# A change to a kernel

A Trainium2 kernel in Tile. Each change is traced through the code before it is run; then its result is given, and at the end why.

## The inputs

The reference program's inputs, by name, type and shape:

~~~text
L0_attn_x: float32 [4, 512, 128]
L0_attn_WQ: float32 [128, 128]
L0_attn_WK: float32 [128, 128]
L0_attn_WV: float32 [128, 128]
L0_attn_WO: float32 [128, 128]
L0_ffn_Wr: float32 [128, 8]
L0_ffn_W1: float32 [8, 128, 512]
L0_ffn_b1: float32 [8, 512]
L0_ffn_W2: float32 [8, 512, 128]
L0_ffn_b2: float32 [8, 128]
L1_attn_ln1_g: float32 [128]
L1_attn_ln1_b: float32 [128]
L1_attn_Wq: float32 [128, 1024]
L1_attn_bq: float32 [1024]
L1_attn_Wk: float32 [128, 1024]
L1_attn_bk: float32 [1024]
L1_attn_Wv: float32 [128, 1024]
L1_attn_bv: float32 [1024]
L1_attn_Wg: float32 [128, 1024]
L1_attn_bg: float32 [1024]
L1_attn_decay_logit: float32 [16]
L1_attn_Wo: float32 [1024, 128]
L1_attn_bo: float32 [128]
L1_attn_ln2_g: float32 [128]
L1_attn_ln2_b: float32 [128]
L1_attn_W1: float32 [128, 512]
L1_attn_b1: float32 [512]
L1_attn_W2: float32 [512, 128]
L1_attn_b2: float32 [128]
L1_ffn_w1_w: float32 [512, 128]
L1_ffn_w1_s: float32 [512]
L1_ffn_w2_w: float32 [512, 128]
L1_ffn_w2_s: float32 [512]
L1_ffn_h1_w: float32 [512, 512]
L1_ffn_h1_s: float32 [512]
L1_ffn_h2_w: float32 [512, 512]
L1_ffn_h2_s: float32 [512]
L1_ffn_w3_w: float32 [128, 512]
L1_ffn_w3_s: float32 [128]
~~~

## The kernel

This version passes the check below.

~~~python
import math
from contextlib import ExitStack
import concourse.bass as bass
import concourse.tile as tile
from concourse import mybir
from concourse.bass import ts
from concourse.masks import make_identity
from concourse._compat import with_exitstack
F32 = mybir.dt.float32
F32R = mybir.dt.float32r
I32 = mybir.dt.int32
BF16 = mybir.dt.bfloat16
AF = mybir.ActivationFunctionType
ALU = mybir.AluOpType
AX = mybir.AxisListType
PSUM = bass.MemoryType.PSUM
DRAM = bass.MemoryType.DRAM
P = 128
D = 128
NB = 4
S = 512
TB = S // P
NT = NB * TB
EPS = 1e-5
NEG = -1e30
H0, DK, HP, NG = 16, 8, 32, 4
RS, RZ, RM = 32, 33, 35
E, F, FC = 8, 512, 4
CAP = max(1, int(NB * S * 1.25 / E))
NCC = 8
SCALE1 = 64 ** -0.5
@with_exitstack
def block_kernel(ctx: ExitStack, tc: tile.TileContext, i: dict, out: bass.AP):
    nc = tc.nc
    const = ctx.enter_context(tc.tile_pool(name="const", bufs=1))
    state = ctx.enter_context(tc.tile_pool(name="state", bufs=1))
    wpool = ctx.enter_context(tc.tile_pool(name="wpool", bufs=1))
    small = ctx.enter_context(tc.tile_pool(name="small", bufs=4))
    work = ctx.enter_context(ExitStack())
    ypool = work.enter_context(tc.tile_pool(name="ypool", bufs=2))
    att = work.enter_context(tc.tile_pool(name="att", bufs=2))
    stk = work.enter_context(tc.tile_pool(name="stk", bufs=1))
    ew = work.enter_context(tc.tile_pool(name="ew", bufs=3))
    rt = work.enter_context(tc.tile_pool(name="rt", bufs=1))
    scr = work.enter_context(tc.tile_pool(name="scr", bufs=NB, space=DRAM))
    ps_s = work.enter_context(tc.tile_pool(name="ps_s", bufs=2, space=PSUM))
    ps_o = work.enter_context(tc.tile_pool(name="ps_o", bufs=1, space=PSUM))
    ps_d = work.enter_context(tc.tile_pool(name="ps_d", bufs=2, space=PSUM))
    def mm(*args, **kwargs):
        return tc.keep_in_program_order(nc.tensor.matmul(*args, **kwargs))
    def transpose(dst, src):
        tc.keep_in_program_order(nc.tensor.transpose(dst, src, ident))
    class Turn:
        tile = ps_d.tile
    turn = Turn()
    def bank(name, tag="pt", shape=(P, S)):
        return ps_d.tile(list(shape), F32, tag=tag, name=name, bufs=2 if tag == "pt" else 1)
    def load(pool, name, src, shape, queue=nc.sync):
        t = pool.tile(shape, F32, name=f"w_{name}", tag=f"w_{name}")
        queue.dma_start(t, src)
        return t
    def blk(t, b):
        return t[:, ts(b, TB), :]
    def tiles(t):
        return t.rearrange("p (t q) -> p t q", q=P)
    xs = state.tile([P, NT, D], F32, name="xs")
    x_v = i["x"].rearrange("(n p) d -> p n d", p=P)
    nc.sync.dma_start(blk(xs, 0), blk(x_v, 0))
    wq, wk, wv, wo0 = (load(const, n, i[n], [P, D], nc.scalar) for n in ("WQ", "WK", "WV", "WO"))
    mhalf = const.tile([P, TB], F32, name="mhalf")
    nc.gpsimd.memset(mhalf, -0.5)
    ident = const.tile([P, P], F32, name="ident")
    make_identity(nc, ident)
    identb = const.tile([P, P], BF16, name="identb")
    make_identity(nc, identb)
    mask_q = const.tile([P, 2, P], BF16, name="mask_q")
    nc.gpsimd.memset(mask_q, 0.0)
    nc.gpsimd.affine_select(
        out=mask_q, in_=mask_q, compare_op=ALU.is_ge, fill=NEG, base=0,
        pattern=[[0, 2], [-1, P]], channel_multiplier=1,
    )
    def layernorm(src, dst):
        st = small.tile([P, TB, 6], F32, tag="ln_st", name="ln_st")
        mv = small.tile([P, TB, 2], F32, tag="ln_mv", name="ln_mv")
        ve = small.tile([P, TB], F32, tag="ln_ve", name="ln_ve")
        rs = small.tile([P, TB], F32, tag="ln_rs", name="ln_rs")
        for t in range(TB):
            nc.vector.bn_stats(st[:, t, :], src[:, t, :])
        for t in range(TB):
            nc.vector.bn_aggr(mv[:, t, :], st[:, t, :])
        nc.vector.tensor_scalar(ve, mv[:, :, 1], EPS, None, ALU.add)
        nc.gpsimd.tensor_tensor(rs, ve, mhalf, ALU.pow)
        for t in range(TB):
            nc.vector.tensor_scalar(
                dst[:, t, :], src[:, t, :], mv[:, t, 0:1], rs[:, t : t + 1],
                ALU.subtract, ALU.mult,
            )
    def flip(src):
        pt = turn.tile([P, TB, P], F32, tag="pt", name="pt")
        for t in range(TB):
            transpose(pt[:, t, :], src[:, t, :])
        return pt
    def flat(pt):
        return pt.rearrange("p t q -> p (t q)")
    def normed(src):
        y = ypool.tile([P, TB, D], F32, tag="y", name="y")
        layernorm(src, y)
        return y
    def turned(y, gain=None, shift=None):
        yT = ypool.tile([P, S], F32, tag="yT", name="yT", bufs=3)
        if gain is None:
            nc.scalar.copy(yT, flat(flip(y)))
        else:
            nc.scalar.activation(yT, flat(flip(y)), AF.Identity, bias=shift, scale=gain)
        return yT
    def run(stage):
        for _ in stage:
            pass
    def weave(main, side, share=1.0):
        ahead, behind = 0.0, 0.0
        for took in main:
            ahead += took
            while side is not None and behind < ahead:
                took = next(side, None)
                if took is None:
                    side = None
                else:
                    behind += took * share
        if side is not None:
            run(side)
    def chain(*stages):
        for stage in stages:
            yield from stage
    scale0 = 1.0 / math.sqrt(DK)
    qs = [stk.tile([P, 2, S], F32R, name=f"qs{g}") for g in range(NG)]
    ks = [stk.tile([P, 2, S], F32R, name=f"ks{g}") for g in range(NG)]
    vs = stk.tile([P, TB, H0, HP], F32, name="vs")
    def project(b):
        y = normed(blk(xs, b))
        yield 5.0
        yT = turned(y)
        yield 1.5
        pqk = ps_s.tile([P, 2, S], F32, tag="s", name="pqk")
        mm(pqk[:, 0, :], lhsT=wq, rhs=yT, start=True, stop=True)
        yield 0.9
        mm(pqk[:, 1, :], lhsT=wk, rhs=yT, start=True, stop=True)
        hl = att.tile([P, 2, 2, S], F32R, tag="hl", name="hl", bufs=1)
        rows = []
        for x, n in enumerate("qk"):
            nc.scalar.copy(hl[:, x, 0, :], pqk[:, x, :])
            nc.vector.tensor_tensor(hl[:, x, 1, :], pqk[:, x, :], hl[:, x, 0, :], ALU.subtract)
            d = scr.tile([P, 2, 2, S], F32, tag=f"rows_{n}", name=f"rows_{n}")
            for half in range(2):
                nc.sync.dma_start(
                    d[:, half] if n == "q" else d[:, :, half],
                    hl[:, x, half].bitcast(F32).unsqueeze(1).to_broadcast([P, 2, S]),
                )
            rows.append(d.rearrange("(n h d) a b s -> h (d a b) n s", h=2, d=DK))
        for g in range(NG):
            for dst, src in ((qs[g], rows[0]), (ks[g], rows[1])):
                for h2 in range(2):
                    nc.sync.dma_start(
                        dst[64 * h2 : 64 * h2 + RS].bitcast(F32), src[h2, :, 2 * g : 2 * g + 2]
                    )
        yield 0.9
        pv = turn.tile([P, TB, D], F32, tag="pt", name="pv")
        for t in range(TB):
            mm(pv[:, t, :], lhsT=yT[:, ts(t, P)], rhs=wv, start=True, stop=True)
        nc.vector.tensor_copy(vs[:, :, :, 0:DK], pv.rearrange("p t (h d) -> p t h d", d=DK))
        yield 1.0
    def score(rows, lhs, rhs, t, pairs, lo, hi):
        n = hi - lo
        ps = ps_s.tile([P, 2, S], F32, tag="s", name="s")
        v = ps[:, :, : len(pairs) * n].rearrange("p j (i n) -> p j i n", n=n)
        for x, pr in enumerate(pairs):
            for j in range(2):
                r = slice(64 * j, 64 * j + rows)
                mm(v[:, j, x, :], lhsT=lhs[r, pr, ts(t, P)], rhs=rhs[r, pr, lo:hi],
                   start=(x == 0), stop=False, skip_group_check=True)
        return v
    def maxima(g):
        mx = att.tile([P, TB, 2, 2], F32, tag="mx", name="mx")
        for t, pairs in ((0, (0, 1)), (1, (0, 1)), (2, (0,)), (2, (1,)), (3, (0,)), (3, (1,))):
            v = score(RZ, qs[g], ks[g], t, pairs, 0, (t + 1) * P)
            for j in range(2):
                mm(v[:, j, :, ts(t, P)], lhsT=identb, rhs=mask_q[:, : len(pairs), :],
                   start=False, stop=True, skip_group_check=True)
            nc.vector.tensor_reduce(
                mx[:, t, pairs[0] : pairs[-1] + 1, :].rearrange("p i j -> p j i"),
                v, AX.X, ALU.max, negate=True,
            )
            yield 1.0
        mh = att.tile([P, TB, 2, 2, 2], F32R, tag="mh", name="mh")
        nc.vector.tensor_copy(mh[..., 0], mx)
        nc.vector.tensor_tensor(mh[..., 1], mx, mh[..., 0], ALU.subtract)
        yield 1.0
        pm = turn.tile([8, TB, P], F32, tag="pt", name="pm")
        for t in range(TB):
            transpose(pm[:, t, :], mh[:, t].rearrange("p i j x -> p (i j x)").bitcast(F32))
        mT = att.tile([8, S], F32R, tag="mT", name="mT")
        nc.scalar.copy(mT, pm.rearrange("r t q -> r (t q)"))
        for pr in range(2):
            for j in range(2):
                h = 2 * pr + j
                nc.sync.dma_start(
                    qs[g][64 * j + RZ : 64 * j + RM, pr, :].bitcast(F32),
                    mT[2 * h : 2 * h + 2, :].bitcast(F32),
                )
        yield 0.5
    class Weights:
        def __init__(self, big):
            self.big, self.late = big, None
            self.o = att.tile([P, TB, D], F32, tag="o", name="o", bufs=1)
        def group(self, g):
            po = ps_o.tile([P, S], F32, tag="po", name="po")
            exs = {}
            def unit(t, pairs):
                ps = score(RM, ks[g], qs[g], t, pairs, t * P, S)
                nq = S - t * P
                ex = self.big.tile([P, 2, S], F32, tag="ex", name="ex", bufs=4)
                e = ex[:, :, : len(pairs) * nq].rearrange("p j (i n) -> p j i n", n=nq)
                nc.scalar.activation(e, ps, AF.Exp, scale=scale0)
                nc.gpsimd.affine_select(
                    out=e[..., 0:P], in_=e[..., 0:P], compare_op=ALU.is_ge, fill=0.0, base=0,
                    pattern=[[0, 2], [0, len(pairs)], [1, P]], channel_multiplier=-1,
                )
                for x, pr in enumerate(pairs):
                    exs[t, pr] = e[:, :, x, :]
            def values(t):
                for pr in range(2):
                    for j in range(2):
                        h = 2 * pr + j
                        mm(po[ts(h, HP), t * P :], lhsT=vs[:, t, NG * g + h, :],
                           rhs=exs[t, pr][:, j, :], start=(t == 0), stop=(t == TB - 1))
            def finish():
                values(TB - 1)
                oT = att.tile([P, S], F32, tag="oT", name="oT", bufs=1)
                nc.scalar.copy(oT, po)
                yield 1.5
                pt = flip(tiles(oT)).rearrange("p t (h r) -> p t h r", r=HP)
                rd = small.tile([P, TB, NG], F32, tag="rd", name="rd")
                nc.vector.reciprocal(rd, pt[:, :, :, DK])
                nc.vector.tensor_tensor(
                    self.o[:, :, ts(g, HP)].rearrange("p t (h d) -> p t h d", d=DK),
                    pt[:, :, :, 0:DK],
                    rd.unsqueeze(3).to_broadcast([P, TB, NG, DK]),
                    ALU.mult,
                )
                yield 0.5
            plan = ((0, (0,)), (0, (1,)), (1, (0,)), (1, (1,)), (2, (0, 1)), (3, (0, 1)))
            for u, (t, pairs) in enumerate(plan):
                unit(t, pairs)
                yield 0.5
                if u == 0 and self.late is not None:
                    yield from self.late
                if u in (2, 4, 5):
                    values({2: 0, 4: 1, 5: 2}[u])
                    yield 1.0
            self.late = finish()
        def output(self, b):
            if self.late is not None:
                yield from self.late
            yield 1.0
            ot = att.tile([P, S], F32, tag="ot", name="ot", bufs=1)
            nc.scalar.copy(ot, flat(flip(self.o)))
            yield 1.0
            pa = turn.tile([P, TB, D], F32, tag="pt", name="pa")
            for t in range(TB):
                mm(pa[:, t, :], lhsT=ot[:, ts(t, P)], rhs=wo0, start=True, stop=True)
            nc.vector.tensor_tensor(blk(xs, b), blk(xs, b), pa, ALU.add)
            yield 1.0
    yTs, wTs, wds = {}, {}, {}
    taken = rt.tile([P, 2 * E], F32, name="taken")
    def route(b):
        y = normed(blk(xs, b))
        yield 5.0
        yT = yTs[b] = turned(y)
        yield 1.0
        pl = turn.tile([P, TB, E], F32, tag="pt", name="pl")
        for t in range(TB):
            mm(pl[:, t, :], lhsT=yT[:, ts(t, P)], rhs=wr, start=True, stop=True)
        def wide(t, n=E):
            return t.unsqueeze(2).to_broadcast([P, t.shape[1], n])
        revb = rev.unsqueeze(1).to_broadcast([P, TB, E])
        m = rt.tile([P, TB], F32, name="rt_m", tag="rt_m")
        nc.vector.tensor_reduce(m, pl, AX.X, ALU.max)
        pb = rt.tile([P, TB, E], F32, name="rt_p", tag="rt_p")
        nc.vector.tensor_tensor(pb, pl, wide(m), ALU.subtract)
        nc.scalar.activation(pb, pb, AF.Exp)
        sm = rt.tile([P, TB], F32, name="rt_s", tag="rt_s")
        nc.vector.tensor_reduce(sm, pb, AX.X, ALU.add)
        nc.vector.reciprocal(sm, sm)
        nc.vector.tensor_tensor(pb, pb, wide(sm), ALU.mult)
        oh = rt.tile([P, TB, 2, E], F32, name="rt_oh", tag="rt_oh")
        tv = rt.tile([P, TB, 2], F32, name="rt_tv", tag="rt_tv")
        eq = rt.tile([P, TB, E], F32, name="rt_eq", tag="rt_eq")
        for k in range(2):
            nc.vector.tensor_reduce(tv[:, :, k], pb, AX.X, ALU.max)
            nc.vector.tensor_tensor(eq, pb, wide(tv[:, :, k]), ALU.is_equal)
            nc.vector.tensor_tensor(eq, eq, revb, ALU.mult)
            first = rt.tile([P, TB], F32, name=f"rt_first{k}", tag=f"rt_first{k}")
            nc.vector.tensor_reduce(first, eq, AX.X, ALU.max)
            nc.vector.tensor_tensor(oh[:, :, k, :], revb, wide(first), ALU.is_equal)
            if k == 0:
                nc.vector.scalar_tensor_tensor(pb, oh[:, :, k, :], -2.0, pb, ALU.mult, ALU.add)
        den = rt.tile([P, TB], F32, name="rt_den", tag="rt_den")
        nc.vector.tensor_reduce(den, tv, AX.X, ALU.add)
        nc.vector.reciprocal(den, den)
        nc.vector.tensor_tensor(tv, tv, wide(den, 2), ALU.mult)
        ohf = oh.rearrange("p n k e -> p n (k e)")
        pre = rt.tile([P, TB + 1, 2 * E], F32, name="rt_pre", tag="rt_pre")
        if b == 0:
            nc.vector.memset(taken, 0.0)
        nc.vector.memset(pre[:, 0, :], 0.0)
        for t in range(TB):
            nc.vector.tensor_tensor(pre[:, t + 1, :], pre[:, t, :], ohf[:, t, :], ALU.add)
        yield 9.0
        pr = bank("pr", shape=(P, TB + 1, 2 * E))
        mm(pr[:, 0:TB, :], lhsT=upper, rhs=ohf, start=True, stop=False)
        mm(pr[:, 0:TB, :], lhsT=ones, rhs=pre[:, 0:TB, :], start=False, stop=True)
        mm(pr[:, TB, :], lhsT=ones, rhs=pre[:, TB, :], start=True, stop=True)
        rank = rt.tile([P, TB, 2 * E], F32, name="rt_rank", tag="rt_rank")
        nc.vector.tensor_tensor(
            rank, pr[:, 0:TB, :], taken.unsqueeze(1).to_broadcast([P, TB, 2 * E]), ALU.add
        )
        nc.vector.tensor_tensor(taken, taken, pr[:, TB, :], ALU.add)
        wk2 = rt.tile([P, TB * 2, E], F32, name="rt_wk", tag="rt_wk")
        nc.vector.scalar_tensor_tensor(
            wk2.rearrange("p n e -> p (n e)"), rank.rearrange("p n k -> p (n k)"), CAP + 0.5,
            ohf.rearrange("p n k -> p (n k)"), ALU.is_le, ALU.mult,
        )
        nc.vector.tensor_tensor(wk2, wk2, wide(tv.rearrange("p n k -> p (n k)")), ALU.mult)
        w = rt.tile([P, TB, E], F32, name="rt_w", tag="rt_w")
        w4 = wk2.rearrange("p (n k) e -> p n k e", k=2)
        nc.vector.tensor_tensor(w, w4[:, :, 0, :], w4[:, :, 1, :], ALU.add)
        yield 3.0
        pw = turn.tile([E, TB, P], F32, tag="pt", name="pw")
        for t in range(TB):
            transpose(pw[:, t, :], w[:, t, :])
        wT = wTs[b] = rt.tile([E, S], F32, name="wT", tag="wT", bufs=2)
        nc.scalar.copy(wT, pw.rearrange("e t q -> e (t q)"))
        wd = wds[b] = scr.tile([E, S], F32, tag="wd", name="wd")
        nc.sync.dma_start(wd, wT)
        yield 1.0
    ews = {}
    def fetch(n):
        if n < NB * E and n not in ews:
            e = n % E
            w1 = ew.tile([P, F], F32, tag="ew1", name="ew1")
            nc.sync.dma_start(w1, i["E1"][e])
            w2 = ew.tile([P, FC, D], F32, tag="ew2", name="ew2")
            nc.sync.dma_start(w2, i["E2"][e].rearrange("(c p) d -> p c d", p=P))
            ews[n] = (w1, w2)
    def experts(b, moe):
        acc = moe.tile([P, S], F32, tag="acc", name="acc", bufs=1)
        late = None
        def second(e, hT, w2, wb):
            py = bank("py", "sum")
            for c in range(FC):
                mm(py, lhsT=w2[:, c, :], rhs=hT[c], start=(c == 0), stop=(c == FC - 1))
                yield 0.86
            yw = moe.tile([P, S], F32, tag="yw", name="yw")
            nc.vector.tensor_tensor(yw, py, wb, ALU.mult)
            nc.gpsimd.tensor_tensor(acc, acc, yw, ALU.add)
        for e in range(E):
            n = b * E + e
            fetch(n)
            w1, w2 = ews.pop(n)
            wb = moe.tile([P, S], F32, tag="wb", name="wb", bufs=3)
            nc.sync.dma_start(wb, wds[b][e : e + 1, :].to_broadcast([P, S]))
            fetch(n + 1)
            fetch(n + 2)
            hT = []
            for c in range(FC):
                ph = bank("ph")
                mm(ph, lhsT=w1[:, ts(c, P)], rhs=yTs[b], start=True, stop=True)
                h = moe.tile([P, S], F32, tag="hT", name="hT", bufs=8)
                nc.scalar.activation(h, ph, AF.Gelu, bias=mb1[:, e * FC + c : e * FC + c + 1])
                hT.append(h)
                yield 0.86
            if late is None:
                pb2 = bank("pb2")
                mm(pb2, lhsT=mb2, rhs=wTs[b], start=True, stop=True)
                nc.vector.tensor_copy(acc, pb2)
                yield 0.86
            else:
                yield from second(*late)
            late = (e, hT, w2, wb)
        yield from second(*late)
        yield 2.0
        nc.vector.tensor_tensor(blk(xs, b), blk(xs, b), flip(tiles(acc)), ALU.add)
        yield 0.5
    xins = {}
    def recurrence(b, rec):
        def channels(c):
            def proj(w):
                pp = bank("pp")
                mm(pp, lhsT=w[:, ts(c, P)], rhs=yT, start=True, stop=True)
                return pp
            def col(t):
                return t[:, c : c + 1]
            pk = proj(lk)
            yield 0.86
            k = rec.tile([P, S], F32, tag="k", name="k")
            nc.scalar.activation(k, pk, AF.Identity, bias=col(bk))
            pv = proj(lv)
            kv = rec.tile([P, S], F32, tag="kv", name="kv")
            nc.vector.scalar_tensor_tensor(kv, pv, col(bv), k, ALU.add, ALU.mult)
            st = rec.tile([P, S], F32, tag="st", name="st")
            nc.vector.tensor_tensor_scan(
                st, col(dec).to_broadcast([P, S]), kv, 0.0, ALU.mult, ALU.add
            )
            yield 0.86
            pg = proj(lg)
            g = rec.tile([P, S], F32, tag="g", name="g")
            nc.scalar.activation(g, pg, AF.Tanh, bias=col(bgh), scale=0.5)
            yield 0.86
            pq = proj(lq)
            qst = rec.tile([P, S], F32, tag="qst", name="qst")
            nc.vector.scalar_tensor_tensor(qst, pq, col(bq), st, ALU.add, ALU.mult)
            oc = rec.tile([P, S], F32, tag="oc", name="oc", bufs=3)
            nc.vector.scalar_tensor_tensor(oc, g, 1.0, qst, ALU.add, ALU.mult)
            yield 0.86
            late.append((c, oc))
        def output(c, oc):
            mm(por, lhsT=lo[:, c, :], rhs=oc, start=(c == 0), stop=(c == NCC - 1))
        xin = xins[b] = state.tile([P, TB, D], F32, tag="xin", name="xin", bufs=2)
        layernorm(blk(xs, b), xin)
        y = normed(xin)
        yield 8.0
        yT = turned(y, ln1g, ln1b)
        yield 1.0
        por = bank("por", "sum")
        late = []
        for c in range(NCC):
            yield from channels(c)
            if len(late) > 1:
                output(*late.pop(0))
                yield 0.86
        for x in late:
            yield 1.0
            output(*x)
        oT = rec.tile([P, S], F32, tag="oT1", name="oT1", bufs=1)
        nc.scalar.activation(oT, por, AF.Identity, bias=bo, scale=SCALE1 / 2)
        yield 2.0
        nc.vector.tensor_tensor(xin, xin, flip(tiles(oT)), ALU.add)
        yield 0.5
    def feed(b, ff):
        xin = xins.pop(b)
        y = normed(xin)
        yield 5.0
        hT = turned(y, ln2g, ln2b)
        yield 1.0
        f = []
        for c in range(FC):
            pf = bank("pf")
            mm(pf, lhsT=fw1[:, ts(c, P)], rhs=hT, start=True, stop=True)
            x = ff.tile([P, S], F32, tag="h", name="f", bufs=4)
            nc.scalar.activation(x, pf, AF.Gelu, bias=fb1[:, c : c + 1])
            f.append(x)
            yield 0.86
        nc.gpsimd.tensor_tensor(blk(xs, b), blk(xs, b), xin, ALU.add)
        py = bank("pff", "sum")
        for c in range(FC):
            mm(py, lhsT=fw2[:, c, :], rhs=f[c], start=(c == 0), stop=(c == FC - 1))
            yield 0.86
        fo = ff.tile([P, S], F32, tag="h", name="fo", bufs=4)
        nc.scalar.activation(fo, py, AF.Identity, bias=fb2)
        yield 2.0
        nc.vector.tensor_tensor(blk(xs, b), blk(xs, b), flip(tiles(fo)), ALU.add)
        yield 0.5
    out_v = out.rearrange("b (t p) d -> p b t d", p=P)
    def ternary(b, tern):
        def halves(src, hi, lo, c):
            nc.vector.tensor_copy(hi, src)
            eng = nc.gpsimd if c % 2 == 0 else nc.vector
            eng.tensor_tensor(lo, src, hi, ALU.subtract)
        def pair(tag, bufs):
            return [tern.tile([P, S], F32R, tag=f"{tag}{x}", name=f"{tag}{x}", bufs=bufs) for x in "hl"]
        def mm2(ps, w, xs2, start, stop):
            for n, x in enumerate(xs2):
                mm(ps, lhsT=w, rhs=x, start=start and n == 0, stop=stop and n == 1)
        y = normed(blk(xs, b))
        yield 5.0
        pt = flat(flip(y))
        yT = pair("yT", 1)
        nc.scalar.copy(yT[0], pt)
        nc.vector.tensor_tensor(yT[1], pt, yT[0], ALU.subtract)
        yield 2.0
        src = []
        for c in range(FC):
            pa = bank("pa1")
            mm2(pa, rw["w1_w"][:, 0, ts(c, P)], yT, True, True)
            a = tern.tile([P, S], F32, tag="a", name="a")
            nc.scalar.activation(a, pa, AF.Silu, scale=s1[:, c : c + 1])
            yield 0.5
            pb = bank("pb1")
            mm2(pb, rw["w2_w"][:, 0, ts(c, P)], yT, True, True)
            h = tern.tile([P, S], F32, tag="h", name="h", bufs=4)
            nc.vector.scalar_tensor_tensor(h, pb, s2[:, c : c + 1], a, ALU.mult, ALU.mult)
            p = pair("hh", 8)
            halves(h, p[0], p[1], c)
            src.append(p)
            yield 0.5
        for w, s in ((rw["h1_w"], sh1), (rw["h2_w"], sh2)):
            yield 1.5
            dst = []
            for o in range(FC):
                ph = bank("ph1")
                for c in range(FC):
                    mm2(ph, w[:, c, ts(o, P)], src[c], c == 0, c == FC - 1)
                    yield 0.46
                h = tern.tile([P, S], F32, tag="h", name="h", bufs=4)
                nc.scalar.activation(h, ph, AF.Gelu, scale=s[:, o : o + 1])
                p = pair("hh", 8)
                halves(h, p[0], p[1], o)
                dst.append(p)
            src = dst
        yield 1.5
        py = bank("py3", "sum")
        for c in range(FC):
            mm2(py, rw["w3_w"][:, c, :], src[c], c == 0, c == FC - 1)
            yield 0.46
        yo = tern.tile([P, S], F32, tag="h", name="yo", bufs=4)
        nc.vector.tensor_scalar(yo, py, w3s, None, ALU.mult)
        yield 1.5
        res = tern.tile([P, TB, D], F32, tag="h", name="res", bufs=4)
        nc.vector.tensor_tensor(res, blk(xs, b), flip(tiles(yo)), ALU.add)
        nc.sync.dma_start(out_v[:, b], res)
    tern_w = {
        n: i[n].rearrange("(c p) o -> p c o", p=P) for n in ("w1_w", "w2_w", "h1_w", "h2_w", "w3_w")
    }
    rw = {n: wpool.tile(list(v.shape), F32R, name=f"r_{n}", tag=f"r_{n}") for n, v in tern_w.items()}
    odd = const.tile([P, len(rw)], F32, name="odd")
    wide_weights = const.tile([1, 1], I32, name="wide_weights")
    def round_weights(pool):
        for n, (key, v) in enumerate(tern_w.items()):
            w = pool.tile(list(v.shape), F32, tag="stage", name="stage", bufs=1)
            nc.sync.dma_start(w, v)
            yield 3.0
            nc.gpsimd.tensor_copy(rw[key], w)
            nc.gpsimd.tensor_tensor(w, w, rw[key], ALU.subtract)
            nc.vector.tensor_reduce(
                odd[:, n : n + 1], w, AX.XY, ALU.max, apply_absolute_value=True
            )
            yield 3.0
        any_odd = const.tile([P, 1], F32, name="any_odd")
        nc.vector.tensor_reduce(any_odd, odd, AX.X, ALU.max)
        nc.vector.tensor_scalar(any_odd, any_odd, 0.0, None, ALU.not_equal)
        n_odd = turn.tile([P, 1], F32, tag="pt", name="n_odd")
        mm(n_odd, lhsT=ones, rhs=any_odd, start=True, stop=True)
        nc.vector.tensor_copy(wide_weights, n_odd[0:1, :])
        yield 0.5
    def phase():
        return tc.tile_pool(name="phase", bufs=2, side="right", reuse_waits="tile")
    for g in range(NG):
        nc.gpsimd.memset(qs[g].bitcast(F32), 0.0)
        (nc.gpsimd if g else nc.vector).memset(ks[g].bitcast(F32), 1.0)
        if g == 0:
            nc.gpsimd.memset(vs, 0.0)
            nc.gpsimd.memset(vs[:, :, :, DK : DK + 1], 1.0)
    run(project(0))
    for b in range(1, NB):
        nc.sync.dma_start(blk(xs, b), blk(x_v, b))
    upper = const.tile([P, P], F32, name="upper")
    nc.gpsimd.memset(upper, 1.0)
    nc.gpsimd.affine_select(
        out=upper, in_=upper, compare_op=ALU.is_ge, fill=0.0, base=0,
        pattern=[[1, P]], channel_multiplier=-1,
    )
    ones = const.tile([P, P], F32, name="ones")
    nc.gpsimd.memset(ones, 1.0)
    rev = const.tile([P, E], F32, name="rev")
    for e in range(E):
        nc.gpsimd.memset(rev[:, e : e + 1], float(E - e))
    wr = load(wpool, "wr", i["Wr"], [P, E])
    mb1 = load(wpool, "mb1", i["eb1"], [P, E * FC])
    mb2 = load(wpool, "mb2", i["eb2"], [E, D])
    fetch(0)
    fetch(1)
    with phase() as big:
        second = Weights(big)
        run(maxima(0))
        run(maxima(1))
        for g in range(NG):
            if g + 2 < NG:
                weave(second.group(g), maxima(g + 2))
            else:
                run(second.group(g))
        ln1g, ln1b, ln2g, ln2b, bo, fb2, w3s = (
            load(wpool, n, i[n], [P, 1]) for n in ("ln1_g", "ln1_b", "ln2_g", "ln2_b", "bo", "b2", "w3_s")
        )
        lk, lv, lg, lq = (load(wpool, "l" + n, i["W" + n], [P, NCC * P]) for n in "kvgq")
        bq, bk, bv, bg = (load(wpool, "b" + n, i["b" + n], [P, NCC]) for n in "qkvg")
        lo = load(wpool, "lo", i["Wo"].rearrange("(c p) d -> p c d", p=P), [P, NCC, D])
        dec = wpool.tile([P, NCC], F32, name="dec")
        dl_v = i["decay_logit"].rearrange("(c t) -> t c", t=2)
        for t in range(2):
            nc.sync.dma_start(dec[ts(t, 64), :], dl_v[t : t + 1, :].to_broadcast([64, NCC]))
        fw1 = load(wpool, "fw1", i["W1"], [P, F])
        fw2 = load(wpool, "fw2", i["W2"].rearrange("(c p) d -> p c d", p=P), [P, FC, D])
        fb1 = load(wpool, "fb1", i["b1"], [P, FC])
        s1, s2, sh1, sh2 = (load(wpool, n, i[n], [P, FC]) for n in ("w1_s", "w2_s", "h1_s", "h2_s"))
        run(second.output(0))
        weave(route(0), project(1))
        nc.scalar.activation(dec, dec, AF.Tanh, scale=0.5)
        nc.vector.tensor_scalar(dec, dec, 1.0, 0.5, ALU.add, ALU.mult)
        bgh = wpool.tile([P, NCC], F32, name="bgh")
        nc.vector.tensor_scalar(bgh, bg, 0.5, None, ALU.mult)
    for b in range(NB):
        more = b + 1 < NB
        with phase() as big:
            side = [maxima(g) for g in range(NG)] if more else []
            if b == 0:
                side = [round_weights(big)] + side
            weave(experts(b, big), chain(*side), 1.4)
        with phase() as big:
            if more:
                second = Weights(big)
            weave(recurrence(b, big), chain(*(second.group(g) for g in range(NG))) if more else None)
        with phase() as big:
            side = []
            if more:
                side = [second.output(b + 1), route(b + 1)]
            if b + 2 < NB:
                side.append(project(b + 2))
            weave(chain(feed(b, big), ternary(b, big)), chain(*side))
    work.close()
    general = nc.values_load(wide_weights[0:1, 0:1], min_val=0, max_val=P)
    with tc.If(general > 0), tc.tile_pool(name="gen", bufs=1) as gen, tc.tile_pool(
        name="ps_n", bufs=2, space=PSUM
    ) as ps_n:
        turn.tile = ps_n.tile
        def full(src, w, nc_in, o, tag):
            ph = ps_n.tile([P, S], F32, tag=tag, name=tag)
            for c in range(nc_in):
                mm(ph, lhsT=w[:, c, ts(o, P)], rhs=src[:, c, :], start=(c == 0), stop=(c == nc_in - 1))
            return ph
        gw = {}
        for n, v in tern_w.items():
            gw[n] = gen.tile(list(v.shape), F32, tag=f"g_{n}", name=f"g_{n}")
            nc.sync.dma_start(gw[n], v)
        for b in range(NB):
            yT = gen.tile([P, 1, S], F32, tag="g_y", name="g_y")
            y = gen.tile([P, TB, D], F32, tag="g_yt", name="g_yt")
            layernorm(blk(xs, b), y)
            nc.scalar.copy(yT[:, 0, :], flip(y).rearrange("p t q -> p (t q)"))
            h = gen.tile([P, FC, S], F32, tag="g_h0", name="g_h0")
            a = gen.tile([P, S], F32, tag="g_a", name="g_a")
            for c in range(FC):
                pa = full(yT, gw["w1_w"], 1, c, "g_pa")
                pb = full(yT, gw["w2_w"], 1, c, "g_pb")
                nc.scalar.activation(a, pa, AF.Silu, scale=s1[:, c : c + 1])
                nc.vector.scalar_tensor_tensor(
                    h[:, c, :], pb, s2[:, c : c + 1], a, ALU.mult, ALU.mult
                )
            for w, s, tag in ((gw["h1_w"], sh1, "g_h1"), (gw["h2_w"], sh2, "g_h2")):
                nxt = gen.tile([P, FC, S], F32, tag=tag, name=tag)
                for o in range(FC):
                    ph = full(h, w, FC, o, "g_pa")
                    nc.scalar.activation(nxt[:, o, :], ph, AF.Gelu, scale=s[:, o : o + 1])
                h = nxt
            py = full(h, gw["w3_w"], FC, 0, "g_pb")
            yo = gen.tile([P, S], F32, tag="g_yo", name="g_yo")
            nc.vector.tensor_scalar(yo, py, w3s, None, ALU.mult)
            res = gen.tile([P, TB, D], F32, tag="g_res", name="g_res")
            nc.vector.tensor_tensor(res, blk(xs, b), flip(tiles(yo)), ALU.add)
            nc.sync.dma_start(out_v[:, b], res)
def _columns(v):
    return v.reshape(-1, P).T
def kernel(**inputs):
    import numpy as _np
    import concourse.bacc as _bacc
    import concourse.tile as _tile
    from concourse import mybir as _mybir
    from concourse.bass_utils import run_bass_kernel_spmd as _run
    a0 = {k[8:]: _np.asarray(v) for k, v in inputs.items() if k.startswith("L0_attn_")}
    f0 = {k[7:]: _np.asarray(v) for k, v in inputs.items() if k.startswith("L0_ffn_")}
    a1 = {k[8:]: _np.asarray(v) for k, v in inputs.items() if k.startswith("L1_attn_")}
    f1 = {k[7:]: _np.asarray(v) for k, v in inputs.items() if k.startswith("L1_ffn_")}
    laid = {"x": a0["x"].reshape(NB * S, D)}
    laid |= {n: a0[n] for n in ("WQ", "WK", "WV", "WO")}
    laid |= {"Wr": f0["Wr"], "E1": f0["W1"], "E2": f0["W2"], "eb1": _columns(f0["b1"]), "eb2": f0["b2"]}
    laid |= {n: a1[n] for n in ("Wq", "Wk", "Wv", "Wg", "Wo", "W1", "W2", "decay_logit")}
    laid |= {n: _columns(a1[n]) for n in ("ln1_g", "ln1_b", "ln2_g", "ln2_b", "bq", "bk", "bv", "bg", "bo", "b1", "b2")}
    laid |= {n: f1[n].T for n in ("w1_w", "w2_w", "h1_w", "h2_w", "w3_w")}
    laid |= {n: _columns(f1[n]) for n in ("w1_s", "w2_s", "h1_s", "h2_s", "w3_s")}
    nc = _bacc.Bacc("TRN2", target_bir_lowering=False, num_devices=1)
    arrays, args = {}, {}
    for name, v in laid.items():
        v = _np.ascontiguousarray(v)
        arrays[f"in_{name}_dram"] = v
        args[name] = nc.dram_tensor(
            f"in_{name}_dram", v.shape, _mybir.dt.from_np(v.dtype), kind="ExternalInput"
        ).ap()
    out = nc.dram_tensor("out_0_dram", (NB, S, D), F32, kind="ExternalOutput").ap()
    with _tile.TileContext(nc) as tc:
        block_kernel(tc, args, out)
    r = _run(nc, [arrays], core_ids=[0])
    return r.results[0]["out_0_dram"]
~~~

## The check

Each version is built for the chip and then run in the instruction-level simulator with its race detector on. The run must end, and the outputs must be finite and agree with the reference within bounds. A version can fail by a data race, a semaphore race, a deadlock, NaN or inf, wrong values, a read of memory that it has not written, or a refusal by the build. The simulator fills memory that was never written with NaN and refuses most reads of bytes that still belong to an earlier tile. Tile gives a tile its slot at its first write; tiles of one tag take their slots in the order in which the code first writes them, while other ready work may be reordered; a deadlock over slots is found when the kernel is built.

## Change 1, to the kernel above

~~~diff
--- before.py
+++ after.py
@@ -24,7 +24,6 @@
 EPS = 1e-5
 NEG = -1e30
 H0, DK, HP, NG = 16, 8, 32, 4
-RS, RZ, RM = 32, 33, 35
 E, F, FC = 8, 512, 4
 CAP = max(1, int(NB * S * 1.25 / E))
 NCC = 8
@@ -73,11 +72,11 @@
     make_identity(nc, ident)
     identb = const.tile([P, P], BF16, name="identb")
     make_identity(nc, identb)
-    mask_q = const.tile([P, 2, P], BF16, name="mask_q")
+    mask_q = const.tile([P, P], BF16, name="mask_q")
     nc.gpsimd.memset(mask_q, 0.0)
     nc.gpsimd.affine_select(
         out=mask_q, in_=mask_q, compare_op=ALU.is_ge, fill=NEG, base=0,
-        pattern=[[0, 2], [-1, P]], channel_multiplier=1,
+        pattern=[[-1, P]], channel_multiplier=1,
     )
     def layernorm(src, dst):
         st = small.tile([P, TB, 6], F32, tag="ln_st", name="ln_st")
@@ -116,26 +115,25 @@
     def run(stage):
         for _ in stage:
             pass
-    def weave(main, side, share=1.0):
-        ahead, behind = 0.0, 0.0
-        for took in main:
-            ahead += took
-            while side is not None and behind < ahead:
-                took = next(side, None)
-                if took is None:
-                    side = None
-                else:
-                    behind += took * share
-        if side is not None:
-            run(side)
+    def weave(*streams):
+        live = [[0.0, n, stage, stretch] for n, (stage, stretch) in enumerate(streams)]
+        while live:
+            first = min(live, key=lambda x: x[:2])
+            took = next(first[2], None)
+            if took is None:
+                live.remove(first)
+            else:
+                first[0] += took * first[3]
     def chain(*stages):
         for stage in stages:
             yield from stage
     scale0 = 1.0 / math.sqrt(DK)
-    qs = [stk.tile([P, 2, S], F32R, name=f"qs{g}") for g in range(NG)]
-    ks = [stk.tile([P, 2, S], F32R, name=f"ks{g}") for g in range(NG)]
+    qs = [stk.tile([P, S], F32R, name=f"qs{g}") for g in range(NG)]
+    ks = [stk.tile([P, S], F32R, name=f"ks{g}") for g in range(NG)]
+    mhs = [stk.tile([P, TB, NG, HP], F32R, name=f"mh{x}") for x in range(2)]
+    spread = stk.tile([P, P], F32R, name="spread")
     vs = stk.tile([P, TB, H0, HP], F32, name="vs")
-    def project(b):
+    def project(b, big):
         y = normed(blk(xs, b))
         yield 5.0
         yT = turned(y)
@@ -144,7 +142,7 @@
         mm(pqk[:, 0, :], lhsT=wq, rhs=yT, start=True, stop=True)
         yield 0.9
         mm(pqk[:, 1, :], lhsT=wk, rhs=yT, start=True, stop=True)
-        hl = att.tile([P, 2, 2, S], F32R, tag="hl", name="hl", bufs=1)
+        hl = big.tile([P, 2, 2, S], F32R, tag="hl", name="hl", bufs=1)
         rows = []
         for x, n in enumerate("qk"):
             nc.scalar.copy(hl[:, x, 0, :], pqk[:, x, :])
@@ -155,58 +153,56 @@
                     d[:, half] if n == "q" else d[:, :, half],
                     hl[:, x, half].bitcast(F32).unsqueeze(1).to_broadcast([P, 2, S]),
                 )
-            rows.append(d.rearrange("(n h d) a b s -> h (d a b) n s", h=2, d=DK))
+            rows.append(d.rearrange("(g h) a b s -> g (h a b) s", g=NG))
         for g in range(NG):
-            for dst, src in ((qs[g], rows[0]), (ks[g], rows[1])):
-                for h2 in range(2):
-                    nc.sync.dma_start(
-                        dst[64 * h2 : 64 * h2 + RS].bitcast(F32), src[h2, :, 2 * g : 2 * g + 2]
-                    )
+            nc.sync.dma_start(qs[g].bitcast(F32), rows[0][g])
+            nc.sync.dma_start(ks[g].bitcast(F32), rows[1][g])
         yield 0.9
         pv = turn.tile([P, TB, D], F32, tag="pt", name="pv")
         for t in range(TB):
             mm(pv[:, t, :], lhsT=yT[:, ts(t, P)], rhs=wv, start=True, stop=True)
         nc.vector.tensor_copy(vs[:, :, :, 0:DK], pv.rearrange("p t (h d) -> p t h d", d=DK))
         yield 1.0
-    def score(rows, lhs, rhs, t, pairs, lo, hi):
-        n = hi - lo
-        ps = ps_s.tile([P, 2, S], F32, tag="s", name="s")
-        v = ps[:, :, : len(pairs) * n].rearrange("p j (i n) -> p j i n", n=n)
-        for x, pr in enumerate(pairs):
-            for j in range(2):
-                r = slice(64 * j, 64 * j + rows)
-                mm(v[:, j, x, :], lhsT=lhs[r, pr, ts(t, P)], rhs=rhs[r, pr, lo:hi],
-                   start=(x == 0), stop=False, skip_group_check=True)
-        return v
+    def quad():
+        return [ps_s.tile([P, 2, S], F32, tag="s", name="s") for _ in range(2)]
+    def product(quad, lhs, rhs, lo, hi, at, start=False):
+        for h in range(NG):
+            mm(quad[h // 2][:, h % 2, at : at + hi - lo], lhsT=lhs[ts(h, HP), :],
+               rhs=rhs[ts(h, HP), lo:hi], start=start, stop=False, skip_group_check=True)
     def maxima(g):
-        mx = att.tile([P, TB, 2, 2], F32, tag="mx", name="mx")
-        for t, pairs in ((0, (0, 1)), (1, (0, 1)), (2, (0,)), (2, (1,)), (3, (0,)), (3, (1,))):
-            v = score(RZ, qs[g], ks[g], t, pairs, 0, (t + 1) * P)
-            for j in range(2):
-                mm(v[:, j, :, ts(t, P)], lhsT=identb, rhs=mask_q[:, : len(pairs), :],
-                   start=False, stop=True, skip_group_check=True)
-            nc.vector.tensor_reduce(
-                mx[:, t, pairs[0] : pairs[-1] + 1, :].rearrange("p i j -> p j i"),
-                v, AX.X, ALU.max, negate=True,
-            )
-            yield 1.0
-        mh = att.tile([P, TB, 2, 2, 2], F32R, tag="mh", name="mh")
+        mx = att.tile([P, TB, NG], F32, tag="mx", name="mx")
+        for part in ((3,), (2,), (1, 0)):
+            pq = quad()
+            at = 0
+            for t in part:
+                product(pq, qs[g][:, ts(t, P)], ks[g], 0, (t + 1) * P, at, start=(at == 0))
+                at += (t + 1) * P
+            at = 0
+            for t in part:
+                for h in range(NG):
+                    mm(pq[h // 2][:, h % 2, at + t * P : at + (t + 1) * P], lhsT=identb, rhs=mask_q,
+                       start=False, stop=True, skip_group_check=True)
+                at += (t + 1) * P
+            at = 0
+            for t in part:
+                for pr in range(2):
+                    nc.vector.tensor_reduce(
+                        mx[:, t, ts(pr, 2)], pq[pr][:, :, at : at + (t + 1) * P], AX.X, ALU.max,
+                        negate=True,
+                    )
+                at += (t + 1) * P
+            yield 1.6
+        mh = mhs[g % 2]
         nc.vector.tensor_copy(mh[..., 0], mx)
         nc.vector.tensor_tensor(mh[..., 1], mx, mh[..., 0], ALU.subtract)
         yield 1.0
-        pm = turn.tile([8, TB, P], F32, tag="pt", name="pm")
-        for t in range(TB):
-            transpose(pm[:, t, :], mh[:, t].rearrange("p i j x -> p (i j x)").bitcast(F32))
-        mT = att.tile([8, S], F32R, tag="mT", name="mT")
-        nc.scalar.copy(mT, pm.rearrange("r t q -> r (t q)"))
-        for pr in range(2):
-            for j in range(2):
-                h = 2 * pr + j
-                nc.sync.dma_start(
-                    qs[g][64 * j + RZ : 64 * j + RM, pr, :].bitcast(F32),
-                    mT[2 * h : 2 * h + 2, :].bitcast(F32),
-                )
+        pm = turn.tile([P, TB, P], F32, tag="pt", name="pm")
+        for t in range(TB):
+            transpose(pm[:, t, :], mh[:, t].rearrange("p h r -> p (h r)").bitcast(F32))
+        mT = mTs[g] = att.tile([P, S], F32R, tag="mT", name="mT", bufs=NG)
+        nc.scalar.copy(mT, flat(pm))
         yield 0.5
+    mTs = {}
     class Weights:
         def __init__(self, big):
             self.big, self.late = big, None
@@ -214,29 +210,37 @@
         def group(self, g):
             po = ps_o.tile([P, S], F32, tag="po", name="po")
             exs = {}
-            def unit(t, pairs):
-                ps = score(RM, ks[g], qs[g], t, pairs, t * P, S)
-                nq = S - t * P
-                ex = self.big.tile([P, 2, S], F32, tag="ex", name="ex", bufs=4)
-                e = ex[:, :, : len(pairs) * nq].rearrange("p j (i n) -> p j i n", n=nq)
-                nc.scalar.activation(e, ps, AF.Exp, scale=scale0)
-                nc.gpsimd.affine_select(
-                    out=e[..., 0:P], in_=e[..., 0:P], compare_op=ALU.is_ge, fill=0.0, base=0,
-                    pattern=[[0, 2], [0, len(pairs)], [1, P]], channel_multiplier=-1,
-                )
-                for x, pr in enumerate(pairs):
-                    exs[t, pr] = e[:, :, x, :]
+            def unit(part):
+                pq = quad()
+                at = 0
+                for t in part:
+                    product(pq, ks[g][:, ts(t, P)], qs[g], t * P, S, at, start=(at == 0))
+                    product(pq, spread, mTs[g], t * P, S, at)
+                    at += S - t * P
+                for pr in range(2):
+                    ex = self.big.tile([P, 2, S], F32, tag="ex", name="ex", bufs=4)
+                    nc.scalar.activation(ex[:, :, :at], pq[pr][:, :, :at], AF.Exp, scale=scale0)
+                    step = S - part[0] * P
+                    e = ex.rearrange("p j (i n) -> p j i n", n=step if len(part) > 1 else S)
+                    e = e[:, :, : len(part), 0:P]
+                    nc.gpsimd.affine_select(
+                        out=e, in_=e, compare_op=ALU.is_ge, fill=0.0, base=0,
+                        pattern=[[0, 2], [0, len(part)], [1, P]], channel_multiplier=-1,
+                    )
+                    at = 0
+                    for t in part:
+                        exs[t, pr] = ex[:, :, at : at + S - t * P]
+                        at += S - t * P
             def values(t):
-                for pr in range(2):
-                    for j in range(2):
-                        h = 2 * pr + j
-                        mm(po[ts(h, HP), t * P :], lhsT=vs[:, t, NG * g + h, :],
-                           rhs=exs[t, pr][:, j, :], start=(t == 0), stop=(t == TB - 1))
+                for h in range(NG):
+                    mm(po[ts(h, HP), t * P :], lhsT=vs[:, t, NG * g + h, :],
+                       rhs=exs[t, h // 2][:, h % 2, :], start=(t == 0), stop=(t == TB - 1))
             def finish():
-                values(TB - 1)
+                values(2)
+                values(3)
                 oT = att.tile([P, S], F32, tag="oT", name="oT", bufs=1)
                 nc.scalar.copy(oT, po)
-                yield 1.5
+                yield 2.0
                 pt = flip(tiles(oT)).rearrange("p t (h r) -> p t h r", r=HP)
                 rd = small.tile([P, TB, NG], F32, tag="rd", name="rd")
                 nc.vector.reciprocal(rd, pt[:, :, :, DK])
@@ -247,15 +251,18 @@
                     ALU.mult,
                 )
                 yield 0.5
-            plan = ((0, (0,)), (0, (1,)), (1, (0,)), (1, (1,)), (2, (0, 1)), (3, (0, 1)))
-            for u, (t, pairs) in enumerate(plan):
-                unit(t, pairs)
-                yield 0.5
-                if u == 0 and self.late is not None:
-                    yield from self.late
-                if u in (2, 4, 5):
-                    values({2: 0, 4: 1, 5: 2}[u])
-                    yield 1.0
+            unit((0,))
+            yield 1.0
+            if self.late is not None:
+                yield from self.late
+            unit((1,))
+            yield 1.0
+            values(0)
+            yield 1.5
+            unit((2, 3))
+            yield 1.0
+            values(1)
+            yield 1.2
             self.late = finish()
         def output(self, b):
             if self.late is not None:
@@ -358,7 +365,7 @@
             py = bank("py", "sum")
             for c in range(FC):
                 mm(py, lhsT=w2[:, c, :], rhs=hT[c], start=(c == 0), stop=(c == FC - 1))
-                yield 0.86
+            yield 3.44
             yw = moe.tile([P, S], F32, tag="yw", name="yw")
             nc.vector.tensor_tensor(yw, py, wb, ALU.mult)
             nc.gpsimd.tensor_tensor(acc, acc, yw, ALU.add)
@@ -366,7 +373,7 @@
             n = b * E + e
             fetch(n)
             w1, w2 = ews.pop(n)
-            wb = moe.tile([P, S], F32, tag="wb", name="wb", bufs=3)
+            wb = moe.tile([P, S], F32, tag="wb", name="wb", bufs=2)
             nc.sync.dma_start(wb, wds[b][e : e + 1, :].to_broadcast([P, S]))
             fetch(n + 1)
             fetch(n + 2)
@@ -374,7 +381,7 @@
             for c in range(FC):
                 ph = bank("ph")
                 mm(ph, lhsT=w1[:, ts(c, P)], rhs=yTs[b], start=True, stop=True)
-                h = moe.tile([P, S], F32, tag="hT", name="hT", bufs=8)
+                h = moe.tile([P, S], F32, tag="hT", name="hT", bufs=6)
                 nc.scalar.activation(h, ph, AF.Gelu, bias=mb1[:, e * FC + c : e * FC + c + 1])
                 hT.append(h)
                 yield 0.86
@@ -463,7 +470,7 @@
         py = bank("pff", "sum")
         for c in range(FC):
             mm(py, lhsT=fw2[:, c, :], rhs=f[c], start=(c == 0), stop=(c == FC - 1))
-            yield 0.86
+        yield 3.44
         fo = ff.tile([P, S], F32, tag="h", name="fo", bufs=4)
         nc.scalar.activation(fo, py, AF.Identity, bias=fb2)
         yield 2.0
@@ -492,12 +499,13 @@
             pa = bank("pa1")
             mm2(pa, rw["w1_w"][:, 0, ts(c, P)], yT, True, True)
             a = tern.tile([P, S], F32, tag="a", name="a")
-            nc.scalar.activation(a, pa, AF.Silu, scale=s1[:, c : c + 1])
+            nc.scalar.activation(a, pa, AF.Tanh, scale=s1h[:, c : c + 1])
+            nc.vector.scalar_tensor_tensor(a, a, 1.0, pa, ALU.add, ALU.mult)
             yield 0.5
             pb = bank("pb1")
             mm2(pb, rw["w2_w"][:, 0, ts(c, P)], yT, True, True)
             h = tern.tile([P, S], F32, tag="h", name="h", bufs=4)
-            nc.vector.scalar_tensor_tensor(h, pb, s2[:, c : c + 1], a, ALU.mult, ALU.mult)
+            nc.vector.scalar_tensor_tensor(h, pb, s12[:, c : c + 1], a, ALU.mult, ALU.mult)
             p = pair("hh", 8)
             halves(h, p[0], p[1], c)
             src.append(p)
@@ -509,7 +517,7 @@
                 ph = bank("ph1")
                 for c in range(FC):
                     mm2(ph, w[:, c, ts(o, P)], src[c], c == 0, c == FC - 1)
-                    yield 0.46
+                yield 1.84
                 h = tern.tile([P, S], F32, tag="h", name="h", bufs=4)
                 nc.scalar.activation(h, ph, AF.Gelu, scale=s[:, o : o + 1])
                 p = pair("hh", 8)
@@ -520,7 +528,7 @@
         py = bank("py3", "sum")
         for c in range(FC):
             mm2(py, rw["w3_w"][:, c, :], src[c], c == 0, c == FC - 1)
-            yield 0.46
+        yield 1.84
         yo = tern.tile([P, S], F32, tag="h", name="yo", bufs=4)
         nc.vector.tensor_scalar(yo, py, w3s, None, ALU.mult)
         yield 1.5
@@ -553,13 +561,15 @@
         yield 0.5
     def phase():
         return tc.tile_pool(name="phase", bufs=2, side="right", reuse_waits="tile")
-    for g in range(NG):
-        nc.gpsimd.memset(qs[g].bitcast(F32), 0.0)
-        (nc.gpsimd if g else nc.vector).memset(ks[g].bitcast(F32), 1.0)
-        if g == 0:
-            nc.gpsimd.memset(vs, 0.0)
-            nc.gpsimd.memset(vs[:, :, :, DK : DK + 1], 1.0)
-    run(project(0))
+    nc.gpsimd.memset(spread.bitcast(F32), 0.0)
+    for h in range(NG):
+        nc.gpsimd.memset(spread[HP * h : HP * h + 2].bitcast(F32), 1.0)
+    for mh in mhs:
+        nc.vector.memset(mh.bitcast(F32), 0.0)
+    nc.gpsimd.memset(vs, 0.0)
+    nc.gpsimd.memset(vs[:, :, :, DK : DK + 1], 1.0)
+    with phase() as big:
+        run(project(0, big))
     for b in range(1, NB):
         nc.sync.dma_start(blk(xs, b), blk(x_v, b))
     upper = const.tile([P, P], F32, name="upper")
@@ -584,7 +594,7 @@
         run(maxima(1))
         for g in range(NG):
             if g + 2 < NG:
-                weave(second.group(g), maxima(g + 2))
+                weave((second.group(g), 1.0), (maxima(g + 2), 1.0))
             else:
                 run(second.group(g))
         ln1g, ln1b, ln2g, ln2b, bo, fb2, w3s = (
@@ -601,30 +611,38 @@
         fw2 = load(wpool, "fw2", i["W2"].rearrange("(c p) d -> p c d", p=P), [P, FC, D])
         fb1 = load(wpool, "fb1", i["b1"], [P, FC])
         s1, s2, sh1, sh2 = (load(wpool, n, i[n], [P, FC]) for n in ("w1_s", "w2_s", "h1_s", "h2_s"))
-        run(second.output(0))
-        weave(route(0), project(1))
+        weave((chain(second.output(0), route(0)), 1.0), (project(1, big), 1.0))
         nc.scalar.activation(dec, dec, AF.Tanh, scale=0.5)
         nc.vector.tensor_scalar(dec, dec, 1.0, 0.5, ALU.add, ALU.mult)
         bgh = wpool.tile([P, NCC], F32, name="bgh")
         nc.vector.tensor_scalar(bgh, bg, 0.5, None, ALU.mult)
-    for b in range(NB):
-        more = b + 1 < NB
+        s1h = wpool.tile([P, FC], F32, name="s1h")
+        nc.vector.tensor_scalar(s1h, s1, 0.5, None, ALU.mult)
+        s12 = wpool.tile([P, FC], F32, name="s12")
+        nc.vector.tensor_tensor(s12, s1h, s2, ALU.mult)
+    for b in range(NB + 1):
         with phase() as big:
-            side = [maxima(g) for g in range(NG)] if more else []
-            if b == 0:
-                side = [round_weights(big)] + side
-            weave(experts(b, big), chain(*side), 1.4)
+            streams = []
+            if b < NB:
+                streams.append((experts(b, big), 1.0))
+            if b > 0:
+                streams.append((chain(feed(b - 1, big), ternary(b - 1, big)), 1.2))
+            else:
+                streams.append((round_weights(big), 1.2))
+            if b + 1 < NB:
+                streams.append((chain(*(maxima(g) for g in range(NG))), 2.0))
+            weave(*streams)
+        if b == NB:
+            break
         with phase() as big:
-            if more:
+            streams = [(recurrence(b, big), 1.0)]
+            if b + 1 < NB:
                 second = Weights(big)
-            weave(recurrence(b, big), chain(*(second.group(g) for g in range(NG))) if more else None)
-        with phase() as big:
-            side = []
-            if more:
-                side = [second.output(b + 1), route(b + 1)]
-            if b + 2 < NB:
-                side.append(project(b + 2))
-            weave(chain(feed(b, big), ternary(b, big)), chain(*side))
+                rest = [second.output(b + 1), route(b + 1)]
+                if b + 2 < NB:
+                    rest.append(project(b + 2, big))
+                streams.append((chain(*(second.group(g) for g in range(NG)), *rest), 0.8))
+            weave(*streams)
     work.close()
     general = nc.values_load(wide_weights[0:1, 0:1], min_val=0, max_val=P)
     with tc.If(general > 0), tc.tile_pool(name="gen", bufs=1) as gen, tc.tile_pool(
~~~

### Trace

1. The hunks in order.
 - The `RS, RZ, RM` constants go, and `mask_q` becomes [P,P].
 - `weave` becomes a least-time scheduler over N streams.
 - `qs`/`ks` become [P,S]; `mhs` (2) and `spread` are new; `hl` moves from `att` to the phase pool.
 - The DRAM rows regroup as `(g h) a b s -> g (h a b) s`.
 - `score` becomes `quad`/`product` with 32-row operands, using both `ps_s` slots (4 banks). `maxima` runs parts (3),(2),(1,0), and `mT` becomes [P,S] with bufs=NG.
 - `unit` takes parts, and `finish` does values 2 and 3.
 - `experts`: `wb` bufs 3→2, `hT` bufs 8→6, and the yield moves out of the `py` loop. Feed and ternary get the same yield move.
 - Silu becomes Tanh with `s1h`/`s12`.
 - The driver puts experts, feed/ternary of the previous block and maxima in one phase.

2. Row layout. `d` is [128,2,2,S], and g=4 leaves h=32, so each group has 32·4=128 rows. One head is 8 channels·4 = 32 rows, matching `ts(h, HP)`. Half `a` serves q and half `b` serves k, so every hi/lo product appears once. All 128 rows of `qs[g]` and `ks[g]` are written by the two DMAs, so dropping their memsets leaves nothing unwritten.

3. Can row tiles collide in PSUM? `quad[h // 2][:, h % 2]` gives row tile h its own bank, and the `spread` product reuses the same h and bank. The mask matmul uses all 128 rows. The Trainium skill's PSUM page warns about different row tiles in one bank; here each 32-row tile keeps to its bank.

4. Written bits. Part (1,0): t=1 has at=0, start=True, columns 0..255. t=0 has at=256, start=False, on cleared bits, so it overwrites columns 256..383. Masks land at 128..255 and 256..383, the diagonal blocks. Unit (2,3): t=2 fills 0..255 and t=3 fills 256..383, then `spread` adds. The select view has n=256, i=2, taking 0..127 and 256..383. All of it is inside the 384 columns that Exp wrote.

5. The maximum's path. `mhs` is zeroed, and columns 0 and 1 of each 32 hold hi and lo. The transpose puts them on rows 32h and 32h+1, and `spread` has ones exactly there. The unused rows are zero times zero. `mTs` is defined before any generator runs. mT has 4 slots: in the first phase each g takes one, and `group` reads it before the next block's maxima.

6. Silu: a=(tanh(s1·pa/2)+1)·pa, then times s1·s2/2 and pb. That equals silu(s1·pa)·s2·pb, since silu(z)=z(1+tanh(z/2))/2. `s1h` and `s12` are written before the loop. DVE reads one PSUM tensor per instruction.

7. `ps_s` holding across a yield: `pqk` stays open over `yield 0.9`. Streams running beside `project` are output/route or recurrence, none of which calls `quad`. Beside recurrence, the groups precede it in the same chain.

8. SBUF is tight. Pools outside the phase, in bytes per partition: const 4256, state 12288, wpool 48416, small 1024, ypool 10240, att 14464, stk 29184, ew 12288, rt 5824; sum 137984. Phase for b≥1: acc 2048, yw 4096, wb 4096, hT 12288, h 8192, yT pair 4096, a 4096, hh 32768; sum 71680. The total is 209664 against about 212992 (208 KiB). It fits by about 3.3 KB.

9. `sum` has one PSUM slot, shared in the phase of experts, feed and ternary by `py`, `pff` and `py3`. Each group of matmuls is now issued without a yield, and the reader (`yw`, `fo`, `yo`) needs no later matmul. The slot can be freed. `wb`: e+2 needs `wb` of e, whose last reader is traced in iteration e+1, so two slots suffice.

10. `hT` with bufs=6. Iteration e writes four hT tiles, and only then does `yield from second(*late)` read the four of e-1. For e=1: hT(0,0..3) hold four slots and hT(1,0), hT(1,1) take the last two. The Gelu into hT(1,2) needs `second(0)`'s matmul c=0, and hT(1,3) needs its matmul c=1. Until then `ph` c=2 and c=3 occupy both `pt` slots. Alone this drains: `second(0)` uses the `sum` bank, so the PE reaches it. Does another stream place a `pt` matmul between `ph` c=3 and `second`?

11. Phase b=0. Experts' steps run at 0, .86, 1.72, 2.58, 3.44 (pb2); then e=1 at 4.30, 5.16, 6.02, 6.88; `second` at 7.74; period 6.88. The windows are (6.88,7.74), (13.76,14.62), (20.64,21.5), (27.52,28.38), (34.4,35.26), (41.28,42.14), (48.16,49.02). `pm` of maxima (stretch 2.0) runs at 11.6, 24.2, 36.8, 49.4, and `n_odd` at 36.0. None is inside a window, so this phase gets through.

12. Phase b=1. Feed(0) has stretch 1.2: `normed` at 0, yield 5.0 → 6.0; `turned` at 6.0, yield 1.0 → 7.2; `pf` c=0 at 7.2. Experts traces `ph` c=3 of e=1 at 6.88 and moves to 7.74; maxima stands at 9.6. The minimum is 7.2, so `mm(pf, lhsT=fw1...)` is traced between `ph` c=3 and `second(0)`.

13. Following it: `pf = bank("pf")` has tag `pt`, bufs=2. Both slots are held by `ph` c=2 and c=3, whose only readers are the Gelus waiting for hT slots 7 and 8. Those slots are freed by `second(0)`'s matmuls. `mm` wraps every matmul in `tc.keep_in_program_order`, so those follow `pf`. `pf` waits for Gelu(1,2), Gelu(1,2) waits for `second(0)`, and `second(0)` waits for `pf`. The cycle closes. The body of `keep_in_program_order` is not printed; its name and use say that PE order is pinned.

14. Could the earlier `turned` at 6.0 change this? Its flip is traced before c=2 (6.02), and a scalar copy frees it, so c=2 and c=3 still both get slots. With the former bufs=8 all eight hT tiles fit and no Gelu waited on a `second` traced after it. The cycle comes from the six slots together with the interleaved streams.

15. Weighing. Layout, PSUM bits, activation algebra and space close. The slot cycle in phase b=1 is fixed by the trace order and does not depend on timing, so it should be met when the kernel is built, before any value is compared. The forecast is a deadlock over the `hT` and `pt` slots.

Verdict before the run: it deadlocks (chance of passing: 12 in 100).

### Result

The version deadlocked.

~~~text
DeadlockException: Deadlock detected!
Tile ew2_2310 (needed by I-2311, InstDMACopy from kernel.py::359) is waiting for a slot of tag 'ew2' (without tag= or offset=, a tile's tag is its name) of pool 'ew' (bufs=3); all of that tag's slots are held by ew2_1406, ew2_1470, ew2_2241.
Tile rt_pre_5048 (needed by I-5049, InstMemset from kernel.py::321) is waiting for a slot of tag 'rt_pre' (without tag= or offset=, a tile's tag is its name) of pool 'rt' (bufs=1); all of that tag's slots are held by rt_pre_3574.
Tile wb_2383 (needed by I-2384, InstDMACopy from kernel.py::377) is waiting for a slot of tag 'wb' (without tag= or offset=, a tile's tag is its name) of pool 'phase' (bufs=2); all of that tag's slots are held by wb_2237, wb_2306.
Tile hT_2329 (needed by I-2330, InstActivation from kernel.py::385) is waiting for a slot of tag 'hT' (without tag= or offset=, a tile's tag is its name) of pool 'phase' (bufs=6); all of that tag's slots are held by hT_2245, hT_2281, hT_2285, hT_2289, hT_2314, hT_2318.
Tile pf_2357 (needed by I-2358, InstMatmult from kernel.py::49) is waiting for a slot of tag 'pt' of pool 'ps_d' (bufs=2); all of that tag's slots are held by ph_2327, ph_2353.
Tile ew1_2461 (needed by I-2462, InstDMACopy from kernel.py::357) is waiting for a slot of tag 'ew1' (without tag= or offset=, a tile's tag is its name) of pool 'ew' (bufs=3); all of that tag's slots are held by ew1_2239, ew1_2308, ew1_2385.
If the tiles on a line above must be live at the same time, raise bufs= for their tag or give some of them another tag.
  line 715, in kernel: with _tile.TileContext(nc) as tc:
~~~

## Trying a fix

Steps 10, 12 and 13 found this cycle: hT_2329 waits behind six held slots, pf_2357 waits because ph_2327 and ph_2353 hold both pt slots, and the matmuls in `second` that would free an hT slot follow pf. `bufs=6` on hT set it off. Eight slots would break step 8's space total, so here `second` is issued earlier.

~~~diff
--- before.py
+++ after.py
@@ -380,4 +380,6 @@
             hT = []
             for c in range(FC):
+                if c == 2 and late is not None:
+                    yield from second(*late)
                 ph = bank("ph")
                 mm(ph, lhsT=w1[:, ts(c, P)], rhs=yTs[b], start=True, stop=True)
@@ -391,6 +393,4 @@
                 nc.vector.tensor_copy(acc, pb2)
                 yield 0.86
-            else:
-                yield from second(*late)
             late = (e, hT, w2, wb)
         yield from second(*late)
~~~

Four hT tiles of the previous expert and two of the current one fill six slots. `second` now precedes the third `ph`, so no Gelu waits for a later matmul, whatever another stream inserts. The order of additions into `acc`, the two wb slots and the space total of 209664 bytes stay as they were. The main risk is a race, a wrong value or another slot cycle in the new scores or streams that the deadlock hid. Chance of passing: 79 in 100.

The patched version passed the check.

The run confirms that the cycle is gone and that no other fault stops the check; the patched version was not run on a chip. For the check the patch cures the fault, since `second` has read the previous expert's tiles before the third tile is due. It keeps the six slots and the mixed streams. It gives up some distance: for every expert but the first and the last, only two `ph` matmuls, where there were the previous expert's four `py` matmuls and four `ph`, now separate its last Gelu from its `py` matmuls in this stream; for the last, none do.

## Why change 1 failed

The deciding rule is that the work that frees a slot must not itself wait, through another slot or through a pinned order, for the work that needs that slot. A reader traced after the waiter is allowed as long as no such cycle closes; here `pf`, pinned in front of `second`, closed one. Before the change `hT` had `bufs=8`, room for two experts' tiles, and `feed` ran in a different phase from `experts`. The waits on `wb`, `ew1`, `ew2` and `rt_pre` are likely consequences.

On a chip. The build stops while the instructions are being ordered, so no program exists and nothing reaches a chip.

On a chip. The build stops while the instructions are being ordered, so no program exists and nothing reaches a chip.

The trace in hindsight. The forecast of a deadlock was right, and steps 10, 12 and 13 decided it. One detail of step 14 is false: `feed` calls `turned(y, ln2g, ln2b)`, so the flip is freed by an Identity activation and not by a scalar copy, which changes nothing in the argument. Step 13 rested on the unprinted body of `keep_in_program_order`; the deadlock agrees with its reading that PE order is pinned. The patched version, which changes only where `second` is traced, passed, and that agrees with the same reading.

To carry over. When a change lowers `bufs` of a tag or interleaves another stream on a shared PSUM tag, count the tiles live before their reader is traced, and check whether the other stream's order-pinned matmul can come in front of that reader.
